# Two routed expert layers around a gated decayed linear-attention layer

A Trainium2 kernel in raw Bass, and a series of changes to it. Each change is traced through the code, then its result is given.

The kernel normalises 4096 token rows, routes each to one of 8 experts, and uses indirect DMAs from the Pool queue to sort the rows into slot tiles in DRAM, 23 tiles per unit and two units per layer. For each expert pass the SP queue loads slots into a 24-entry ring and weights into `w1_ring`; the tensor engine transposes and multiplies, the scalar and vector engines apply bias and ReLU, the vector engine adds the residual, and Pool scatters the result to `x1` or `out`. Between the two expert passes, nine attention turns run with a state carried from step to step, and the first steps' normalisation is hooked into the end of the first expert pass. Every engine has its own program, and counted semaphores such as `xT_copied`, `relu_a`, `y_done`, `xn_done` and `xnT_ready` order buffers and PSUM banks between them.

## The inputs

The reference program's inputs, by name, type and shape:

~~~text
L0_attn_x: float32 [4, 1024, 128]
L0_attn_Wq: float32 [128, 128]
L0_attn_Wk: float32 [128, 128]
L0_attn_Wv: float32 [128, 128]
L0_attn_Wo: float32 [128, 128]
L0_attn_gamma: float32 [128]
L0_attn_beta: float32 [128]
L0_attn_Wg1: float32 [128, 8]
L0_attn_Wg2: float32 [8, 128]
L0_ffn_Wr: float32 [8, 128]
L0_ffn_br: float32 [8]
L0_ffn_W1: float32 [8, 512, 128]
L0_ffn_b1: float32 [8, 512]
L0_ffn_W2: float32 [8, 128, 512]
L0_ffn_b2: float32 [8, 128]
~~~

## The kernel

This version passes the check below. Parts that the changes do not touch are left out, as marked.

~~~python
from collections import namedtuple
from contextlib import ExitStack
import numpy as np
import concourse.bass as bass
from concourse import mybir
F32 = mybir.dt.float32
BF16 = mybir.dt.bfloat16
I32 = mybir.dt.int32
ALU = mybir.AluOpType
ACT = mybir.ActivationFunctionType
AX_X = mybir.AxisListType.X
P = 128
BATCH, SEQ, D = 4, 1024, 128
STEPS = SEQ // P
TOKEN_TILES = BATCH * STEPS
EXPERTS, FF = 8, 512
FB = FF // P
GROUPS = 2
GROUP_STEPS = STEPS // GROUPS
GROUP_TILES = TOKEN_TILES // GROUPS
SLOT_TILES = GROUP_TILES + EXPERTS - 1
LAYER_TILES = GROUPS * SLOT_TILES
LAYERS = 2
UNITS = LAYERS * GROUPS
NO_TOKEN = BATCH * SEQ
HEADS = 16
HD = D // HEADS
PAIRS = HEADS // 2
UH = HD * HD
UW = HEADS * UH
EPS = 1e-5
ROW = 272
ID_AT = 2 * D
RING = 24
W1_BUFS = 4
LOAD_SEMS = 8
SCATTER_SEMS = 12
IN_FLIGHT = 2
ROUND = 1.5 * 2.0 ** 23
RSQRT_MAGIC = float(0x5F3759DF + 0x00800000)
ROOT_3_8 = float(np.sqrt(3 / 8))
CONST = {}
_at = 0
for _name, _width in (("ident", P), ("carry_mask", P), ("decay_q", P), ("decay_k", P), ("decay_c", 1),
# ... lines 45 to 48 left out
CONST_W = _at
Step = namedtuple("Step", "n par")
BIAS_W = FF + D
def step(k):
    return Step(k, k % 2)
def wait(eng, sem, value):
    if value > 0:
        eng.wait_ge(sem, value)
class Chain:
    def __init__(self, eng, sem):
        self.eng, self.sem, self.k = eng, sem, 0
    def link(self, ins):
        self.k += 1
        ins.then_inc(self.sem, 1)
        self.eng.wait_ge(self.sem, self.k)
def build(nc, x, w1t, bias, w2t, wrt, br, wqkv, wg1t, wg2, wo, gamma, beta, decay, const, out):
    with ExitStack() as ctx:
        def sb(name, shape, dt=F32):
            return ctx.enter_context(nc.sbuf_tensor(name, shape, dt))
        def pb(name, shape=(P, 512)):
            return ctx.enter_context(nc.psum_tensor(name, list(shape), F32))
        def sem(name):
            return ctx.enter_context(nc.semaphore(name))
        slots_in = [nc.dram_tensor(f"slots_in{u}", (SLOT_TILES * P, ROW), F32, kind="Internal").ap() for u in range(UNITS)]
        x1 = nc.dram_tensor("x1", (BATCH * SEQ, D), F32, kind="Internal").ap()
        rows = sb("rows", [P, TOKEN_TILES * ROW])
        ring = sb("ring", [P, RING * ROW])
        w1_ring = [sb(f"w1_ring{i}", [P, FF]) for i in range(W1_BUFS)]
        w2_sb = sb("w2_sb", [P, EXPERTS * FF])
        b1_rows = sb("b1_rows", [EXPERTS, FF])
        b1_t = sb("b1_t", [P, EXPERTS * FB])
        b2_sb = sb("b2_sb", [P, EXPERTS * D])
        b1_cur = [sb(f"b1_cur{i}", [P, FB]) for i in range(2)]
        slot_xT = [sb(f"slot_xT{i}", [P, P]) for i in range(2)]
# ... lines 83 to 129 left out
        AHEAD, OUTPUT, ROUTED = 0, BATCH, 2 * BATCH
        LN_W = max(3 * BATCH, GROUP_TILES)
# ... lines 132 to 136 left out
        def cst(name, rows_=P):
            a, w = CONST[name]
            return const_sb[0:rows_, a:a + w]
        ident = cst("ident")
        onehot = cst("upper")
        per_batch = lambda ap, w=D: ap.rearrange("p (b d) -> p b d", b=BATCH)
        rows_v = rows[:, :].rearrange("p (t w) -> p t w", w=ROW)
        row_of = lambda t: rows[:, t * ROW:(t + 1) * ROW]
        x_of = lambda t: rows[:, t * ROW:t * ROW + D]
        n_of = lambda t: rows[:, t * ROW + D:t * ROW + 2 * D]
        x_of_step = lambda s: rows_v[:, s * BATCH:(s + 1) * BATCH, 0:D]
        in_ring = lambda G, lo=0, hi=ROW: ring[:, G % RING * ROW + lo:G % RING * ROW + hi]
        ids_in_ring = lambda G: in_ring(G, ID_AT, ID_AT + 1).bitcast(I32)
        x_loaded = [sem(f"x_loaded{c}") for c in range(STEPS)]
        const_loaded, decay_loaded = sem("const_loaded"), sem("decay_loaded")
        router_loaded, attn_w_loaded = sem("router_loaded"), sem("attn_w_loaded")
# ... lines 153 to 159 left out
        logits_added0 = [sem(f"logits_added0_{g}") for g in range(GROUPS)]
        ln_chain0 = [sem(f"ln_chain0_{g}") for g in range(GROUPS)]
        route_chain, onehot_ready, counts_ready, counts_read, slots_known, owners_known = (
            by_unit("route_chain"), by_unit("onehot_ready"), by_unit("counts_ready"), by_unit("counts_read"),
            by_unit("slots_known"), by_unit("owners_known"))
        rows_sorted = by_unit("rows_sorted")
        odd_rows_sorted = {u: sem(f"odd_rows_sorted{u}") for u in range(UNITS) if u % GROUPS == 1}
        slot_loaded = [sem(f"slot_loaded{r}") for r in range(LOAD_SEMS)]
        scattered = [sem(f"scattered{r}") for r in range(SCATTER_SEMS)]
        w1_loaded = [sem(f"w1_loaded{r}") for r in range(W1_BUFS)]
        xT_ready, xT_copied, b1_copied = sem("xT_ready"), sem("xT_copied"), sem("b1_copied")
        up_a, up_b, relu_a, relu_b = sem("up_a"), sem("up_b"), sem("relu_a"), sem("relu_b")
        down_done, biased, y_done = sem("down_done"), sem("biased"), sem("y_done")
        ln_chain, ln_ready, xn_done, xnT_ready, xnT_copied = (
            sem("ln_chain"), sem("ln_ready"), sem("xn_done"), sem("xnT_ready"), sem("xnT_copied"))
        qkv_ready, qkv_done, gate_ready, gate_done = sem("qkv_ready"), sem("qkv_done"), sem("gate_ready"), sem("gate_done")
        outer_done, kd_done, qT_ready, qdT_done = sem("outer_done"), sem("kd_done"), sem("qT_ready"), sem("qdT_done")
# ... lines 177 to 179 left out
        on_done, onT_ready, onT_copied, gated, wo_ready, res_done = (
            sem("on_done"), sem("onT_ready"), sem("onT_copied"), sem("gated"),
            sem("wo_ready"), sem("res_done"))
        b2_halved, carry_aged = sem("b2_halved"), sem("carry_aged")
        delta_masked = sem("delta_masked")
        first_outer_done, table_loaded = sem("first_outer_done"), sem("table_loaded")
        WARM0, WARM1 = 3, 4
        TURNS = range(-1, STEPS)
        ln_turn = lambda k: max(k + 1, 0)
        EARLY_SCATTERS = 6
        ROUTE_TURN = GROUP_STEPS - 1 + 3
        xT_bank, bank_a, bank_b, y_bank = bank[0], bank[1], bank[2], bank[6]
        counts_bank = bank[5]
        router_bank = [bank[4], bank[7]]
        SMALL = 11
        wait_scattered = lambda eng, G: eng.wait_ge(scattered[G % SCATTER_SEMS], 16 * (G // SCATTER_SEMS + 1))
        layer_of = lambda G: G // LAYER_TILES
        unit_of = lambda G: G // SLOT_TILES
# ... lines 198 to 209 left out
        def _(sp):
            by_step = lambda ap: ap.rearrange("(b c p) d -> p c b d", b=BATCH, p=P)
            x_v, x1_v = by_step(x), by_step(x1)
            for c in range(STEPS):
                sp.dma_start(x_of_step(c), x_v[:, c]).then_inc(x_loaded[c], 16)
            def fill_slots(u):
                sp.dma_start(slots_in[u].rearrange("(p t) w -> p t w", p=P),
                             fill[:, :].unsqueeze(1).to_broadcast([P, SLOT_TILES, ROW])).then_inc(slots_filled[u], 16)
            sp.wait_ge(fill_ready, 3)
            fill_slots(0)
            fill_slots(1)
            def load_slot(G):
                u = unit_of(G)
                if first_of_unit(G):
                    if u % GROUPS == 1:
                        sp.wait_ge(rows_sorted[u], 16 * GROUP_TILES // 2)
                        sp.wait_ge(odd_rows_sorted[u], 16 * GROUP_TILES // 2)
                    else:
                        sp.wait_ge(rows_sorted[u], 16 * GROUP_TILES)
                if G >= RING:
                    wait_scattered(sp, G - RING)
                at = (G - u * SLOT_TILES) * P
                sp.dma_start(in_ring(G), slots_in[u][at:at + P, :]).then_inc(slot_loaded[G % LOAD_SEMS], 16)
            def load_w1(G):
                if first_of_unit(G):
                    sp.wait_ge(owners_known[unit_of(G)], 1)
                k = G % LAYER_TILES
                e = sp.value_load(owner_ff[0:1, k:k + 1], min_val=0, max_val=(EXPERTS - 1) * FF)
                wait(sp, up_b, G - W1_BUFS + 1)
                sp.dma_start(w1_ring[G % W1_BUFS][:, :], w1t[:, bass.ds(e, FF)]).then_inc(w1_loaded[G % W1_BUFS], 16)
            def load_x1(c):
                sp.dma_start(x_of_step(c), x1_v[:, c]).then_inc(x_loaded[c], 16)
            SLOTS_AHEAD, W1_AHEAD, X1_AT = 6, 3, 32
            def loads(first, end, hooks):
                for G in range(first - SLOTS_AHEAD, end):
                    if G in hooks:
# ... lines 246 to 250 left out
            def first_group_back():
                for G in range(SLOT_TILES):
                    wait_scattered(sp, G)
                for c in range(GROUP_STEPS):
                    load_x1(c)
            loads(0, LAYER_TILES, {X1_AT: first_group_back})
            for G in range(SLOT_TILES, LAYER_TILES):
                wait_scattered(sp, G)
            for c in range(GROUP_STEPS, STEPS):
                load_x1(c)
# ... lines 261 to 263 left out
            for G in range(LAYERS * LAYER_TILES - SCATTER_SEMS, LAYERS * LAYER_TILES):
                wait_scattered(sp, G)
        @block.gpsimd
        def _(pool):
            pool.memset(fill[:, 0:ID_AT], 0.0).then_inc(fill_ready, 1)
            pool.memset(fill[:, ID_AT + 1:ROW], 0.0).then_inc(fill_ready, 1)
            pool.memset(fill[:, ID_AT:ID_AT + 1].bitcast(I32), NO_TOKEN).then_inc(fill_ready, 1)
            pool.memset(rows_v[:, :, ID_AT + 1:ROW], 0.0).then_inc(ids_ready, 1)
            pool.memset(carry[:, :], 0.0).then_inc(carry_done, 1)
            def sort_rows(u):
                pool.wait_ge(rows_kept, (u + 1) * GROUP_STEPS)
                pool.wait_ge(ids_ready, 2)
                pool.wait_ge(slots_known[u], 1)
                pool.wait_ge(slots_filled[u], 16)
                for t in range(GROUP_TILES):
                    done = odd_rows_sorted[u] if u % GROUPS == 1 and t % 2 == 1 else rows_sorted[u]
                    if u % GROUPS == 1:
                        wait(pool, done, 16 * (t // 2))
                    pool.indirect_dma_start(
                        slots_in[u], bass.IndirectOffsetOnAxis(ap=slot_of[u][:, t:t + 1], axis=0),
                        row_of(u % GROUPS * GROUP_TILES + t), None).then_inc(done, 16)
            def scatter(first, end):
                for G in range(first, end):
                    pool.wait_ge(y_done, G + 1)
                    if G >= IN_FLIGHT:
                        wait_scattered(pool, G - IN_FLIGHT)
                    pool.indirect_dma_start(
                        x1 if layer_of(G) == 0 else out, bass.IndirectOffsetOnAxis(ap=ids_in_ring(G), axis=0),
                        in_ring(G, 0, D), None, bounds_check=NO_TOKEN - 1,
                        oob_is_err=False).then_inc(scattered[G % SCATTER_SEMS], 16)
            def decay_keys(n):
                pool.wait_ge(qkv_done, BATCH * (n + 1))
                wait(pool, delta_ready, n - 1)
                pool.tensor_tensor(per_batch(kd[n % 2][:, :]),
                                   qkv[n % 2][:, :].rearrange("p (b w) -> p b w", b=BATCH)[:, :, D:2 * D],
                                   cst("decay_k").unsqueeze(1).to_broadcast([P, BATCH, D]), ALU.mult).then_inc(kd_done, 1)
            def update_carry(n):
                pool.wait_ge(delta_copied, n + 1)
                pool.tensor_tensor(per_batch(carry_new[:, :]), per_batch(carry_new[:, :]),
                                   cst("carry_mask").unsqueeze(1).to_broadcast([P, BATCH, D]),
                                   ALU.mult).then_inc(delta_masked, 1)
                pool.wait_ge(delta_masked, n + 1)
                pool.wait_ge(carry_aged, n + 1)
                pool.tensor_tensor(carry[:, :], carry[:, :], carry_new[:, :], ALU.add).then_inc(carry_done, 1)
            def outer_products(n):
                pool.wait_ge(qkv_done, BATCH * (n + 1))
                wait(pool, state_ready, PAIRS * (n - 1))
                for h in range(2):
                    if n > 0 or h > 0:
# ... lines 313 to 329 left out
        def _(act):
            act.dma_start(const_sb[:, :], const).then_inc(const_loaded, 16)
            act.dma_start(wr_sb[:, :], wrt).then_inc(router_loaded, 16)
            act.dma_start(br_sb[:, :], br.partition_broadcast(P)).then_inc(router_loaded, 16)
# ... lines 334 to 351 left out
            def route_copy(r, par, src):
                act.wait_ge(rnT_ready, r + 1)
                wait(act, logits_ready, r - 1)
                nc.scalar.activation(rnT[par][:, :], src[:, :], ACT.Copy).then_inc(rnT_copied, 1)
            def expert_pass(l, between):
                base, end = l * LAYER_TILES, (l + 1) * LAYER_TILES
                def copy_xT(G):
                    act.wait_ge(xT_ready, G + 1)
                    wait(act, up_b, G - 1)
                    nc.scalar.activation(slot_xT[G % 2][:, :], xT_bank[:, 0:P], ACT.Copy).then_inc(xT_copied, 1)
                def copy_b1(G):
                    if first_of_unit(G):
                        act.wait_ge(owners_known[unit_of(G)], 1)
                    e = act.value_load(owner_fb[0:1, G - base:G - base + 1], min_val=0, max_val=(EXPERTS - 1) * FB)
                    wait(act, relu_b, G - 1)
                    wait(act, relu_a, G - 1)
                    nc.scalar.activation(b1_cur[G % 2][:, :], b1_t[:, bass.ds(e, FB)], ACT.Copy).then_inc(b1_copied, 1)
                def relu_first(G):
                    act.wait_ge(up_a, G + 1)
                    act.wait_ge(b1_copied, G + 1)
                    wait(act, down_done, G - 1)
                    for f in range(2):
                        last = nc.scalar.activation(hT_a[G % 2][:, f * P:(f + 1) * P], bank_a[:, f * P:(f + 1) * P], ACT.Relu,
                                                    bias=b1_cur[G % 2][:, f:f + 1])
                    last.then_inc(relu_a, 1)
                for G in range(base - 1, end):
                    if G - base in between:
                        between[G - base]()
                    if G + 1 < end:
                        copy_b1(G + 1)
                        copy_xT(G + 1)
                    if G >= base:
                        relu_first(G)
            def attn_front(s):
                act.wait_ge(xnT_ready, s.n + 1)
                wait(act, gate_ready, s.n - 1)
                nc.scalar.activation(xnT[s.par][:, :], bank[5][:, :], ACT.Copy).then_inc(xnT_copied, 1)
                if s.n >= 2:
                    age_carry(s.n - 2)
# ... lines 391 to 400 left out
            def gate_tanh(s):
                act.wait_ge(gate_ready, s.n + 1)
                wait(act, gated, s.n - 1)
                nc.scalar.activation(gateT[s.par][:, :], bank[6][:, :], ACT.Tanh, scale=0.5).then_inc(gate_done, 1)
# ... lines 405 to 413 left out
            def normalise_routed(k):
                act.wait_ge(ln_ready, ln_turn(k) + 1)
                for b in range(BATCH):
                    t, col = (k - 2) * BATCH + b, ROUTED + b
                    last = nc.scalar.activation(n_of(t), x_of(t), ACT.Identity,
                                                bias=shift[k % 2][:, col:col + 1], scale=rstd[k % 2][:, col:col + 1])
                last.then_inc(rows_kept, 1)
            def age_carry(k):
                act.wait_ge(delta_ready, k + 1)
                act.wait_ge(carry_done, k + 1)
                act.wait_ge(inter_ready, k + 1)
                nc.scalar.activation(carry[:, :], carry[:, :], ACT.Copy, scale=cst("decay_c")).then_inc(carry_aged, 1)
                nc.scalar.activation(carry_new[:, :], bank[6][:, :], ACT.Copy).then_inc(delta_copied, 1)
            def normalise_ahead(n, par, col):
                wait(act, xnT_ready, n)
                normalise(xn, lambda b: x_of(n * BATCH + b), par, col, xn_done)
            def first_ahead(n):
                act.wait_ge(ln_ready, 1)
                normalise_ahead(n, 0, n * BATCH)
            def attention(k):
                if k + 1 < STEPS:
                    attn_front(step(k + 1))
                else:
                    age_carry(k - 1)
                if 0 <= k - 3:
                    route_copy(STEPS + k - 3, step(k - 3).par, bank[4])
                if k >= 0:
                    gate_tanh(step(k))
                    act.wait_ge(ln_ready, ln_turn(k) + 1)
                if 0 <= k - 1:
                    normalise_output(k)
                if 0 <= k - 1:
                    output_copy(k)
                if 0 <= k and k + 2 < STEPS:
                    normalise_ahead(k + 2, k % 2, AHEAD)
                if 0 <= k - 2:
                    normalise_routed(k)
            def normalise_step(r):
                for b in range(BATCH):
                    t, col = r * BATCH + b, (r - GROUP_STEPS) * BATCH + b
                    last = nc.scalar.activation(n_of(t), x_of(t), ACT.Identity, bias=shift[1][:, col:col + 1],
                                                scale=rstd[1][:, col:col + 1])
                last.then_inc(rows_kept, 1)
            act.wait_ge(table_loaded, 1)
            for r in range(GROUP_STEPS):
                route_copy(r, r % 2, bank[r % 2])
            act.wait_ge(ln_chain0[1], SMALL + 2)
            act.wait_ge(rows_kept, GROUP_STEPS)
            normalise_step(GROUP_STEPS)
            for r in range(GROUP_STEPS, STEPS):
# ... lines 464 to 466 left out
            act.wait_ge(wg_ready, 1)
            nc.scalar.activation(wg_sb[:, :], bank[7][:, 0:D], ACT.Copy)
            nc.scalar.activation(b1_t[:, :].rearrange("p (e f) -> p f e", f=FB),
                                 bank[7][:, D:D + EXPERTS * FB].rearrange("p (f e) -> p f e", f=FB),
                                 ACT.Copy).then_inc(wg_copied, 1)
            act.wait_ge(wg_copied, 1)
            expert_pass(0, {41: lambda: first_ahead(0), 44: lambda: first_ahead(1)})
            act.wait_ge(attn_w_loaded, 16 * 6)
            for k in TURNS:
                attention(k)
            expert_pass(1, {
                1: lambda: route_copy(STEPS + 5, 1, bank[4]), 2: lambda: normalise_output(8),
                3: lambda: output_copy(8), 4: lambda: normalise_routed(8),
# ... lines 480 to 482 left out
        def _(dve):
            def tile_stats(col, src, tiles=BATCH):
                for b in range(tiles):
                    last = nc.vector.bn_stats(st[:, col + b, :], src(b))
                return last
            def small(i, lo, hi, par, chain, base, ready):
                c = slice(lo, hi)
                stt = nc.vector.scalar_tensor_tensor
                dve.wait_ge(chain, base + i + 1)
                if i == 0:
                    nc.vector.tensor_tensor(mean2[:, c], st[:, c, 1], st[:, c, 4], ALU.add)
                    stt(out=var[:, c], in0=st[:, c, 2], scalar=D * EPS, in1=st[:, c, 5], op0=ALU.add, op1=ALU.add)
                    ins = nc.vector.tensor_tensor(tt[:, c], st[:, c, 1], st[:, c, 4], ALU.subtract)
                elif i == 1:
                    ins = nc.vector.tensor_tensor(uu[:, c], tt[:, c], tt[:, c], ALU.mult)
                elif i == 2:
                    ins = stt(out=var[:, c], in0=var[:, c], scalar=4.0 / D, in1=uu[:, c], op0=ALU.mult, op1=ALU.add)
                elif i == 3:
                    ins = nc.vector.tensor_scalar(yy[:, c].bitcast(I32), var[:, c].bitcast(I32), -0.5, RSQRT_MAGIC,
                                                  ALU.mult, ALU.add)
                elif i in (4, 7):
                    ins = nc.vector.tensor_tensor(tt[:, c], yy[:, c], yy[:, c], ALU.mult)
                elif i == 5:
                    ins = stt(out=uu[:, c], in0=tt[:, c], scalar=-0.5 / 4, in1=var[:, c], op0=ALU.mult, op1=ALU.mult)
                elif i == 6:
                    ins = stt(out=yy[:, c], in0=uu[:, c], scalar=1.5, in1=yy[:, c], op0=ALU.add, op1=ALU.mult)
                elif i == 8:
                    ins = stt(out=uu[:, c], in0=tt[:, c], scalar=ROOT_3_8 / 4, in1=var[:, c], op0=ALU.mult, op1=ALU.mult)
                elif i == 9:
                    ins = stt(out=tt[:, c], in0=uu[:, c], scalar=-10 / 8 / ROOT_3_8, in1=uu[:, c], op0=ALU.add, op1=ALU.mult)
                elif i == 10:
                    ins = stt(out=rstd[par][:, c], in0=tt[:, c], scalar=15 / 8, in1=yy[:, c], op0=ALU.add, op1=ALU.mult)
                else:
                    stt(out=shift[par][:, c], in0=mean2[:, c], scalar=-0.5, in1=rstd[par][:, c],
                        op0=ALU.mult, op1=ALU.mult).then_inc(ready, 1)
                    return
                ins.then_inc(chain, 1)
            def route_stats(g):
                for c in range(GROUP_STEPS):
                    r = g * GROUP_STEPS + c
                    dve.wait_ge(x_loaded[r], 16)
                    last = tile_stats(c * BATCH, lambda b: x_of(r * BATCH + b))
                last.then_inc(ln_chain0[g], 1)
                for i in range(SMALL + 1):
                    small(i, 0, GROUP_TILES, g, ln_chain0[g], 0, ln_chain0[g])
            def normalise_first_group():
                dve.wait_ge(ln_chain0[0], SMALL + 2)
                for t in range(GROUP_TILES):
                    ins = nc.vector.tensor_scalar(n_of(t), x_of(t), rstd[0][:, t:t + 1],
                                                  shift[0][:, t:t + 1], ALU.mult, ALU.add)
                    if t % BATCH == BATCH - 1:
                        ins.then_inc(rows_kept, 1)
            def add_router_bias(at, src, tiles, added):
                n = tiles * EXPERTS
                nc.vector.tensor_tensor(
                    logits[:, bass.ds(at, n)].rearrange("p (b e) -> p b e", e=EXPERTS),
                    src[:, 0:n].rearrange("p (b e) -> p b e", e=EXPERTS),
                    br_sb[:, :].unsqueeze(1).to_broadcast([P, tiles, EXPERTS]), ALU.add).then_inc(added, 1)
            chains = [Chain(dve, route_chain[u]) for u in range(UNITS)]
            n_counts = GROUP_TILES * EXPERTS
# ... lines 543 to 583 left out
            def route_owners(u):
# ... lines 585 to 593 left out
                nc.vector.tensor_scalar(owner_fb[:, part], owner_f[:, :], float(FB), None, ALU.mult)
                nc.vector.tensor_scalar(owner_ff[:, part], owner_f[:, :], float(FF), None, ALU.mult).then_inc(owners_known[u], 1)
            def route(u):
                for part in (route_choose, route_read_counts, route_count, route_place, route_owners):
                    part(u)
            def expert_pass(l, between):
                base, end = l * LAYER_TILES, (l + 1) * LAYER_TILES
                def add_b2(G):
                    if first_of_unit(G):
                        dve.wait_ge(owners_known[unit_of(G)], 1)
                    e = dve.value_load(owner_d[0:1, G - base:G - base + 1], min_val=0, max_val=(EXPERTS - 1) * D)
                    dve.wait_ge(slot_loaded[G % LOAD_SEMS], 16 * (G // LOAD_SEMS + 1))
                    nc.vector.tensor_tensor(in_ring(G, 0, D), in_ring(G, 0, D), b2_sb[:, bass.ds(e, D)], ALU.add).then_inc(biased, 1)
                def relu_second(G):
                    dve.wait_ge(up_b, G + 1)
                    dve.wait_ge(b1_copied, G + 1)
                    wait(dve, down_done, G - 1)
                    for f in range(2):
                        last = nc.vector.tensor_scalar(hT_b[G % 2][:, f * P:(f + 1) * P], bank_b[:, f * P:(f + 1) * P],
                                                       b1_cur[G % 2][:, 2 + f:3 + f], 0.0, ALU.add, ALU.max)
                    last.then_inc(relu_b, 1)
                def add_y(G):
                    dve.wait_ge(down_done, G + 1)
                    dve.wait_ge(biased, G + 1)
                    nc.vector.scalar_tensor_tensor(out=in_ring(G, 0, D), in0=y_bank[:, 0:D], scalar=0.5, in1=in_ring(G, 0, D),
                                                   op0=ALU.mult, op1=ALU.add).then_inc(y_done, 1)
                for G in range(base - 1, end + 1):
                    if G - base in between:
                        between[G - base]()
                    if G + 1 < end:
                        add_b2(G + 1)
                    if base <= G < end:
                        relu_second(G)
                    if G > base:
                        add_y(G - 1)
            def front(s):
                dve.wait_ge(qT_ready, s.n + 1)
                wait(dve, inter_ready, s.n - 1)
                nc.vector.tensor_tensor(per_batch(qdT[s.par][:, :]), per_batch(bank[5][:, :]),
                                        cst("decay_q").unsqueeze(1).to_broadcast([P, BATCH, P]),
                                        ALU.mult).then_inc(qdT_done, 1)
            def times_q(s, h):
                q_ = qkv[s.par][:, :].rearrange("p (b w) -> p b w", b=BATCH)
# ... lines 637 to 639 left out
                nc.vector.tensor_tensor(qS[h % 3][:, :].rearrange("p (b a e) -> p b a e", b=BATCH, e=HD),
                                        bank[h % 3][:, :].rearrange("p (b a e) -> p b a e", b=BATCH, e=HD),
                                        q2, ALU.mult).then_inc(qS_done, 1)
            def sum_d(s, h):
                dve.wait_ge(qS_done, PAIRS * s.n + h + 1)
                w = BATCH * 2 * HD
                nc.vector.tensor_reduce(o_in[:, h * w:(h + 1) * w].rearrange("p (a e) -> p a e", e=HD),
                                        qS[h % 3][:, :].rearrange("p (a d e) -> p a e d", d=HD, e=HD),
                                        AX_X, ALU.add).then_inc(o_in_done, 1)
            def join(s):
                dve.wait_ge(inter_ready, s.n + 1)
# ... lines 651 to 653 left out
                nc.vector.tensor_tensor(
                    o_all[:, :].rearrange("p (b h w) -> p b h w", b=BATCH, w=w2),
                    bank[7][:, :].rearrange("p (b h w) -> p b h w", b=BATCH, w=w2),
                    o_in[:, :].rearrange("p (h b w) -> p b h w", b=BATCH, w=w2), ALU.add).then_inc(o_done, 1)
            def gate(s):
                dve.wait_ge(onT_copied, s.n + 1)
                dve.wait_ge(gate_done, s.n + 1)
                wait(dve, wo_ready, s.n)
                nc.vector.scalar_tensor_tensor(out=o_gT[:, :], in0=gateT[s.par][:, :], scalar=1.0, in1=o_nT[:, :],
                                               op0=ALU.add, op1=ALU.mult).then_inc(gated, 1)
            def residual(s):
                dve.wait_ge(wo_ready, s.n + 1)
                nc.vector.scalar_tensor_tensor(out=x_of_step(s.n), in0=per_batch(bank[7][:, :]), scalar=0.5, in1=x_of_step(s.n),
                                               op0=ALU.mult, op1=ALU.add).then_inc(res_done, 1)
            res_tile = lambda s: lambda b: x_of(s * BATCH + b)
            def first_stats():
# ... lines 670 to 672 left out
                last.then_inc(ln_chain, 1)
            def turn_small(k, first, end, lo, hi):
                for i in range(first, end):
                    small(i, lo, hi, k % 2, ln_chain, ln_turn(k) * (SMALL + 1), ln_ready)
            def output_stats(k):
                dve.wait_ge(o_done, k)
                return tile_stats(OUTPUT, lambda b: o_all[:, b * D:(b + 1) * D])
# ... lines 680 to 683 left out
            def router_bias(s):
                dve.wait_ge(logits_ready, STEPS + s + 1)
                add_router_bias(s * BATCH * EXPERTS, bank[4], BATCH, logits_added)
# ... lines 687 to 691 left out
            def attention(k):
                here = step(k)
                if k >= 0:
                    cols = []
                    if k + 2 < STEPS:
                        dve.wait_ge(x_loaded[k + 2], 32)
                        last = tile_stats(AHEAD, res_tile(k + 2))
                        cols.append(AHEAD)
                    if 0 <= k - 1:
                        last = output_stats(k)
                        cols.append(OUTPUT)
                    times_q(here, 0)
                    if 0 <= k - 2:
                        residual_stats(k)
                        cols.append(ROUTED)
                    else:
                        last.then_inc(ln_chain, 1)
                    lo, hi = min(cols), max(cols) + BATCH
                    for h in range(PAIRS):
                        turn_small(k, 2 * h, min(2 * h + 1, SMALL + 1), lo, hi)
                        if h + 1 < PAIRS:
                            times_q(here, h + 1)
                        turn_small(k, 2 * h + 1, min(2 * h + 2, SMALL + 1), lo, hi)
                        sum_d(here, h)
                if k == -1:
                    first_outer()
                if k + 1 < STEPS:
                    front(step(k + 1))
                if 0 <= k:
                    join(here)
                if 0 <= k - 1:
                    gate(step(k - 1))
                if 0 <= k - 3:
                    router_bias(k - 3)
            dve.wait_ge(const_loaded, 16)
            nc.vector.tensor_copy(upper_bf[:, :], cst("upper"))
            nc.vector.tensor_copy(ones_bf[:, :], cst("ones")).then_inc(bf_ready, 1)
            nc.vector.tensor_copy(rows_v[:, :, ID_AT].bitcast(I32), cst("token")).then_inc(ids_ready, 1)
            dve.wait_ge(router_loaded, 32)
            route_stats(0)
# ... lines 732 to 737 left out
            dve.wait_ge(b2_loaded, 16)
            nc.vector.tensor_scalar(b2_sb[:, :], b2_sb[:, :], 0.5, None, ALU.mult).then_inc(b2_halved, 1)
            dve.wait_ge(b2_halved, 1)
            chain_at = lambda first, end: lambda: turn_small(-2, first, end, 0, 2 * BATCH)
# ... lines 742 to 753 left out
                13: lambda: route_place(3), 14: lambda: route_owners(3)})
        @block.tensor
        def _(pe):
            mm = nc.tensor.matmul
            def keep_warm(count):
                for _ in range(count):
                    for r in range(0, P, 32):
                        mm(bank[r // 32][:, :], ident[r:r + 32, :], const_sb[r:r + 32, 0:512], start=True, stop=True)
            def keep_warm_by_columns(count):
                for i in range(count):
                    for c in range(0, P, 32):
                        mm(bank[3][c:c + 32, 0:P], ident[:, 0:32], const_sb[:, 0:P], start=True, stop=True)
            def transpose4(dst, src, done):
                for b in range(BATCH):
                    last = nc.tensor.transpose(dst[:, b * P:(b + 1) * P], src(b), ident)
                last.then_inc(done, 1)
            def route_product(r, par, dst, at):
                pe.wait_ge(rnT_copied, r + 1)
                for b in range(BATCH):
                    last = mm(dst[:, at + b * EXPERTS:at + (b + 1) * EXPERTS], rnT[par][:, b * P:(b + 1) * P], wr_sb[:, :],
                              start=True, stop=True)
                last.then_inc(logits_ready, 1)
            def route_counts(u):
                pe.wait_ge(onehot_ready[u], 1)
                n = GROUP_TILES * EXPERTS
                mm(counts_bank[:, 0:n], upper_bf[:, :], onehot_bf[:, :], start=True, stop=True)
                mm(counts_bank[:, n:2 * n], ones_bf[:, :], onehot_bf[:, :], start=True, stop=True).then_inc(counts_ready[u], 1)
            def expert_pass(l, between):
                base, end = l * LAYER_TILES, (l + 1) * LAYER_TILES
                expert = {}
                def look_up(G):
                    if first_of_unit(G):
                        pe.wait_ge(owners_known[unit_of(G)], 1)
                    expert[G] = pe.value_load(owner_ff[0:1, G - base:G - base + 1], min_val=0, max_val=(EXPERTS - 1) * FF)
                def transpose_x(G):
                    pe.wait_ge(slot_loaded[G % LOAD_SEMS], 16 * (G // LOAD_SEMS + 1))
                    wait(pe, xT_copied, G)
                    nc.tensor.transpose(xT_bank[:, 0:P], in_ring(G, D, 2 * D), ident).then_inc(xT_ready, 1)
                def up(G):
                    pe.wait_ge(xT_copied, G + 1)
                    pe.wait_ge(w1_loaded[G % W1_BUFS], 16 * (G // W1_BUFS + 1))
                    for half, (to, before, done) in enumerate(((bank_a, relu_a, up_a), (bank_b, relu_b, up_b))):
                        wait(pe, before, G)
                        for f in range(2):
                            last = mm(to[:, f * P:(f + 1) * P], w1_ring[G % W1_BUFS][:, (2 * half + f) * P:(2 * half + f + 1) * P],
                                      slot_xT[G % 2][:, :], start=True, stop=True)
                        last.then_inc(done, 1)
                def down(G):
                    pe.wait_ge(relu_a, G + 1)
                    pe.wait_ge(relu_b, G + 1)
                    wait(pe, y_done, G)
                    for f in range(FB):
                        h = (hT_a, hT_b)[f // 2][G % 2]
                        last = mm(y_bank[:, 0:D], h[:, f % 2 * P:(f % 2 + 1) * P], w2_sb[:, bass.ds(expert[G] + f * D, D)],
                                  start=(f == 0), stop=(f == FB - 1))
                    last.then_inc(down_done, 1)
                for G in range(base - 1, end + 1):
                    if G + 1 < end:
                        transpose_x(G + 1)
                    if base <= G < end:
                        up(G)
                        look_up(G)
                    if G > base:
                        down(G - 1)
                    if G - base in between:
                        between[G - base]()
            def norm_transpose(s):
                pe.wait_ge(xn_done, BATCH * (s.n + 1))
                wait(pe, qdT_done, s.n)
                transpose4(bank[5], lambda b: xn[:, b * D:(b + 1) * D], xnT_ready)
            def project(s, b):
# ... lines 825 to 830 left out
                mm(bank[3 + b % 2][:, 0:3 * D], xnT[s.par][:, b * P:(b + 1) * P], wqkv_sb[:, :],
                   start=True, stop=True).then_inc(qkv_ready, 1)
            def gate_product(s):
                if s.n == 0:
                    pe.wait_ge(y_done, LAYER_TILES)
                wait(pe, delta_copied, s.n)
                mm(bank[6][:, :], wg_sb[:, :], xnT[s.par][:, :], start=True, stop=True).then_inc(gate_ready, 1)
            def state_product(s, h):
                if s.n == 0 and h == 0:
# ... lines 840 to 864 left out
            def q_transpose(s):
                pe.wait_ge(qkv_done, BATCH * (s.n + 1))
                transpose4(bank[5], lambda b: qkv[s.par][:, b * 3 * D:b * 3 * D + D], qT_ready)
# ... lines 868 to 871 left out
            def out_product(s):
                pe.wait_ge(gated, s.n + 1)
                pe.wait_ge(o_done, min(s.n + 2, STEPS))
                for b in range(BATCH):
                    last = mm(bank[7][:, b * D:(b + 1) * D], o_gT[:, b * P:(b + 1) * P], wo_sb[:, :], start=True, stop=True)
                last.then_inc(wo_ready, 1)
            def route_transpose(s):
                pe.wait_ge(rows_kept, STEPS + s.n + 1)
                wait(pe, logits_added, s.n)
                transpose4(bank[4], lambda b: n_of(s.n * BATCH + b), rnT_ready)
            def attention(k):
                cur, nxt = step(k), step(k + 1)
                has_cur, has_nxt = 0 <= k < STEPS, 0 <= k + 1 < STEPS
                for h in range(PAIRS):
                    if has_cur:
                        state_product(cur, h)
                    if h == 0 and 0 <= k - 2 < STEPS:
                        out_product(step(k - 2))
                    if has_nxt:
                        if h == 0 and k >= 0:
                            norm_transpose(nxt)
                        if 1 <= h <= BATCH:
                            project(nxt, h - 1)
                        if h == BATCH + 2:
                            q_transpose(nxt)
                    if has_cur and h == BATCH + 1:
                        gate_product(cur)
                    if 0 <= k - 3 and h == BATCH + 2:
                        route_transpose(step(k - 3))
                if has_cur:
                    inter_product(cur)
                    if k + 1 < STEPS:
                        carry_product(cur)
                if 0 <= k - 1 < STEPS:
                    out_transpose(step(k - 1))
                if 0 <= k - 3:
                    s = step(k - 3)
                    route_product(STEPS + s.n, s.par, bank[4], 0)
            pe.wait_ge(const_loaded, 16)
            keep_warm(WARM0)
            keep_warm_by_columns(WARM1)
            pe.wait_ge(router_loaded, 32)
            for g in range(GROUPS):
                for k in range(GROUP_STEPS + 1):
                    r = g * GROUP_STEPS + k
                    if k < GROUP_STEPS:
                        pe.wait_ge(rows_kept, r + 1)
                        wait(pe, rnT_copied, r - 1)
                        transpose4(bank[r % 2], lambda b: n_of(r * BATCH + b), rnT_ready)
# ... lines 921 to 931 left out
                last = nc.tensor.transpose(bank[7][:, D + f * EXPERTS:D + (f + 1) * EXPERTS], b1_rows[:, f * P:(f + 1) * P],
                                           ident[0:EXPERTS, 0:EXPERTS])
            last.then_inc(wg_ready, 1)
            pe.wait_ge(wg_copied, 1)
            pe.wait_ge(w2_loaded, 16)
            pe.wait_ge(rows_sorted[0], 16 * GROUP_TILES)
            keep_warm_by_columns(WARM1)
            expert_pass(0, {42: lambda: norm_transpose(step(0))})
            pe.wait_ge(decay_loaded, 16)
            for k in TURNS:
                attention(k)
                if k == ROUTE_TURN:
                    pe.wait_ge(qdT_done, k + 2)
                    route_counts(2)
# ... lines 946 to 955 left out
def head_slopes():
    start = 2.0 ** (-2.0 ** (-(np.log2(HEADS) - 3)))
    s = np.array([start * start ** i for i in range(HEADS)], dtype=np.float32)
    return (s * np.float32(1.0 + 1e-05)).astype(np.float64)
def constants():
# ... lines 961 to 965 left out
    parts = {
# ... lines 967 to 973 left out
        "not_first": np.tile((np.arange(EXPERTS * GROUP_TILES) % GROUP_TILES != 0)[None, :], (P, 1)),
        "prefer": np.tile((EXPERTS - np.arange(EXPERTS))[None, :], (P, 1)),
        "token": i[:, None] + P * (np.arange(STEPS)[:, None] + STEPS * np.arange(BATCH)[None, :]).reshape(1, -1),
        "slot_tile": np.tile(np.arange(SLOT_TILES)[None, :], (P, 1)),
# ... lines 978 to 980 left out
def kernel(**inputs):
# ... lines 982 to 1004 left out
    args = [nc.dram_tensor(k, v.shape, mybir.dt.from_np(v.dtype), kind="ExternalInput").ap() for k, v in arrays.items()]
    out = nc.dram_tensor("out_x", (BATCH * SEQ, D), F32, kind="ExternalOutput").ap()
# ... lines 1007 to 1010 left out
~~~

## The check

Each version is built for the chip and then run in the instruction-level simulator with its race detector on. The run must end, and the outputs must be finite and agree with the reference within bounds. A version can fail by a data race (a PSUM bank conflict among them), a semaphore race, a deadlock, NaN or inf, wrong values, a read of memory that it has not written, or a refusal by the build. The simulator fills memory that was never written with NaN and refuses most reads of bytes that still belong to an earlier tile.

## Change 1, to the kernel above

~~~diff
--- before.py
+++ after.py
@@ -35,7 +35,6 @@
 W1_BUFS = 4
 LOAD_SEMS = 8
 SCATTER_SEMS = 12
-IN_FLIGHT = 2
 ROUND = 1.5 * 2.0 ** 23
 RSQRT_MAGIC = float(0x5F3759DF + 0x00800000)
 ROOT_3_8 = float(np.sqrt(3 / 8))
@@ -163,7 +162,6 @@
             by_unit("route_chain"), by_unit("onehot_ready"), by_unit("counts_ready"), by_unit("counts_read"),
             by_unit("slots_known"), by_unit("owners_known"))
         rows_sorted = by_unit("rows_sorted")
-        odd_rows_sorted = {u: sem(f"odd_rows_sorted{u}") for u in range(UNITS) if u % GROUPS == 1}
         slot_loaded = [sem(f"slot_loaded{r}") for r in range(LOAD_SEMS)]
         scattered = [sem(f"scattered{r}") for r in range(SCATTER_SEMS)]
         w1_loaded = [sem(f"w1_loaded{r}") for r in range(W1_BUFS)]
@@ -183,7 +181,7 @@
         b2_halved, carry_aged = sem("b2_halved"), sem("carry_aged")
         delta_masked = sem("delta_masked")
         first_outer_done, table_loaded = sem("first_outer_done"), sem("table_loaded")
-        WARM0, WARM1 = 3, 4
+        WARM0, WARM1 = 6, 2
         TURNS = range(-1, STEPS)
         ln_turn = lambda k: max(k + 1, 0)
         EARLY_SCATTERS = 6
@@ -221,11 +219,7 @@
             def load_slot(G):
                 u = unit_of(G)
                 if first_of_unit(G):
-                    if u % GROUPS == 1:
-                        sp.wait_ge(rows_sorted[u], 16 * GROUP_TILES // 2)
-                        sp.wait_ge(odd_rows_sorted[u], 16 * GROUP_TILES // 2)
-                    else:
-                        sp.wait_ge(rows_sorted[u], 16 * GROUP_TILES)
+                    sp.wait_ge(rows_sorted[u], 16 * GROUP_TILES)
                 if G >= RING:
                     wait_scattered(sp, G - RING)
                 at = (G - u * SLOT_TILES) * P
@@ -276,17 +270,14 @@
                 pool.wait_ge(slots_known[u], 1)
                 pool.wait_ge(slots_filled[u], 16)
                 for t in range(GROUP_TILES):
-                    done = odd_rows_sorted[u] if u % GROUPS == 1 and t % 2 == 1 else rows_sorted[u]
-                    if u % GROUPS == 1:
-                        wait(pool, done, 16 * (t // 2))
                     pool.indirect_dma_start(
                         slots_in[u], bass.IndirectOffsetOnAxis(ap=slot_of[u][:, t:t + 1], axis=0),
-                        row_of(u % GROUPS * GROUP_TILES + t), None).then_inc(done, 16)
+                        row_of(u % GROUPS * GROUP_TILES + t), None).then_inc(rows_sorted[u], 16)
             def scatter(first, end):
                 for G in range(first, end):
                     pool.wait_ge(y_done, G + 1)
-                    if G >= IN_FLIGHT:
-                        wait_scattered(pool, G - IN_FLIGHT)
+                    if G >= SCATTER_SEMS:
+                        wait_scattered(pool, G - SCATTER_SEMS)
                     pool.indirect_dma_start(
                         x1 if layer_of(G) == 0 else out, bass.IndirectOffsetOnAxis(ap=ids_in_ring(G), axis=0),
                         in_ring(G, 0, D), None, bounds_check=NO_TOKEN - 1,
@@ -470,7 +461,7 @@
                                  bank[7][:, D:D + EXPERTS * FB].rearrange("p (f e) -> p f e", f=FB),
                                  ACT.Copy).then_inc(wg_copied, 1)
             act.wait_ge(wg_copied, 1)
-            expert_pass(0, {41: lambda: first_ahead(0), 44: lambda: first_ahead(1)})
+            expert_pass(0, {41: lambda: first_ahead(0), 43: lambda: first_ahead(1)})
             act.wait_ge(attn_w_loaded, 16 * 6)
             for k in TURNS:
                 attention(k)
@@ -757,12 +748,7 @@
             mm = nc.tensor.matmul
             def keep_warm(count):
                 for _ in range(count):
-                    for r in range(0, P, 32):
-                        mm(bank[r // 32][:, :], ident[r:r + 32, :], const_sb[r:r + 32, 0:512], start=True, stop=True)
-            def keep_warm_by_columns(count):
-                for i in range(count):
-                    for c in range(0, P, 32):
-                        mm(bank[3][c:c + 32, 0:P], ident[:, 0:32], const_sb[:, 0:P], start=True, stop=True)
+                    mm(bank[3][:, :], ident, const_sb[:, 0:512], start=True, stop=True)
             def transpose4(dst, src, done):
                 for b in range(BATCH):
                     last = nc.tensor.transpose(dst[:, b * P:(b + 1) * P], src(b), ident)
@@ -909,7 +895,6 @@
                     route_product(STEPS + s.n, s.par, bank[4], 0)
             pe.wait_ge(const_loaded, 16)
             keep_warm(WARM0)
-            keep_warm_by_columns(WARM1)
             pe.wait_ge(router_loaded, 32)
             for g in range(GROUPS):
                 for k in range(GROUP_STEPS + 1):
@@ -935,7 +920,7 @@
             pe.wait_ge(wg_copied, 1)
             pe.wait_ge(w2_loaded, 16)
             pe.wait_ge(rows_sorted[0], 16 * GROUP_TILES)
-            keep_warm_by_columns(WARM1)
+            keep_warm(WARM1)
             expert_pass(0, {42: lambda: norm_transpose(step(0))})
             pe.wait_ge(decay_loaded, 16)
             for k in TURNS:
~~~

The change drops `IN_FLIGHT` and `odd_rows_sorted`, so more indirect DMAs may be outstanding, makes `keep_warm` full-array matmuls into `bank[3]`, and moves `first_ahead(1)` from hook 44 to 43. Two things are to be checked: whether each count awaited on `rows_sorted` and `scattered` implies that the transfers it covers have landed, and whether `xnT_ready` can reach 1 while `first_ahead(1)` holds the scalar queue at 43.

`sort_rows` issues `GROUP_TILES` = 16 indirect DMAs per unit, each adding 16 to `rows_sorted[u]`, which ends at 256. `load_slot` and the tensor engine wait for `16 * GROUP_TILES` = 256. The Trainium skill's page "DMA: Bandwidth & Descriptors" says that a partial count on a shared semaphore does not show which transfer landed. Here the whole sum is awaited, so all 16 have landed.

Scatter G uses semaphore G % 12, and `wait_scattered(pool, G - SCATTER_SEMS)` holds it until the previous user of that semaphore has its full 16. One transfer per semaphore is open, so `16 * (G // SCATTER_SEMS + 1)` does cover tile G.

`first_ahead(1)` needs `xnT_ready` at 1 from `norm_transpose(step(0))` at tensor hook 42. Ahead of that hook stand `transpose_x(43)`, `up(42)` and `down(41)`, which need `xT_copied` at 43 and `relu_a` at 42. `copy_xT(42)` and `relu_first(41)` supply them in scalar iteration 41, and `first_ahead(0)` fills `xn` at hook 41. All of it precedes scalar hook 43, so the wait is met.

Verdict: it passes the check.

Result: the version passed the check.

## Change 2, on top of change 1

~~~diff
--- before.py
+++ after.py
@@ -461,7 +461,7 @@
                                  bank[7][:, D:D + EXPERTS * FB].rearrange("p (f e) -> p f e", f=FB),
                                  ACT.Copy).then_inc(wg_copied, 1)
             act.wait_ge(wg_copied, 1)
-            expert_pass(0, {41: lambda: first_ahead(0), 43: lambda: first_ahead(1)})
+            expert_pass(0, {41: lambda: first_ahead(0), 44: lambda: first_ahead(1)})
             act.wait_ge(attn_w_loaded, 16 * 6)
             for k in TURNS:
                 attention(k)
@@ -921,7 +921,7 @@
             pe.wait_ge(w2_loaded, 16)
             pe.wait_ge(rows_sorted[0], 16 * GROUP_TILES)
             keep_warm(WARM1)
-            expert_pass(0, {42: lambda: norm_transpose(step(0))})
+            expert_pass(0, {45: lambda: norm_transpose(step(0))})
             pe.wait_ge(decay_loaded, 16)
             for k in TURNS:
                 attention(k)
~~~

The change moves `first_ahead(1)` from hook 43 to 44 on the scalar engine and `norm_transpose(step(0))` from hook 42 to 45 on the tensor engine. Two things are to be checked: whether `norm_transpose(step(0))` writes `bank[5]` only after earlier readers of that bank are done, and whether the tensor engine can reach hook 45 without any `copy_xT` queued behind `first_ahead(1)`.

`counts_bank` is `bank[5]`: `route_counts` writes it and the vector engine reads it in `route_read_counts`, which `route` lists before `route_owners`. `look_up` holds the tensor engine on `owners_known[0]` at tile 0 and on `owners_known[1]` at tile 23, both raised in `route_owners`. The expert pass uses `bank[0]`, `bank[1]`, `bank[2]` and `bank[6]`. By hook 45 the counts have been read, so the bank is free.

On the scalar engine, `first_ahead(1)` stands at the top of iteration 44 and waits for `xnT_ready` at 1. Tiles 0 to 44 have been copied by then, so `xT_copied` is 45; `copy_xT(45)` and `relu_first(44)` are queued behind the wait.

On the tensor engine, hook 45 ends iteration 45, after `up(45)` and `down(44)`. `up(45)` opens with `pe.wait_ge(xT_copied, G + 1)`, a wait for 46, and the 46th increment is `copy_xT(45)`. That copy waits behind `first_ahead(1)`, which waits for `norm_transpose(step(0))`, which stands behind `up(45)`. `xnT_ready` stays at 0 and `xT_copied` at 45, so neither queue moves.

Verdict: it deadlocks.

Result: the version deadlocked.

~~~text
DeadlockException: Deadlock detected!
simulate(): machine quiescent with 9 timeline(s) still parked — deadlock:
  Core 0: PE waits for ACT, ACT waits for PE.
  Core 0: PE is stuck at I-10461 (EventSemaphore, just before kernel.py:784): xT_copied (Sem186) is 45 and must be >= 46. ACT I-3443 (Activation, kernel.py:352) would add 1, but comes 11 instructions after I-3421, where ACT is stuck; 46 more instructions would add to it.
  Core 0: ACT is stuck at I-3421 (Activation, kernel.py:340): xnT_ready (Sem198) is 0 and must be >= 1. PE I-10509 (Matmult, kernel.py:754) would add 1, but comes 20 instructions after I-10461, where PE is stuck; 7 more instructions would add to it.
[cut]
~~~

## Change 3, on top of change 1

~~~diff
--- before.py
+++ after.py
@@ -461,7 +461,7 @@
                                  bank[7][:, D:D + EXPERTS * FB].rearrange("p (f e) -> p f e", f=FB),
                                  ACT.Copy).then_inc(wg_copied, 1)
             act.wait_ge(wg_copied, 1)
-            expert_pass(0, {41: lambda: first_ahead(0), 43: lambda: first_ahead(1)})
+            expert_pass(0, {41: lambda: first_ahead(0), 44: lambda: first_ahead(1)})
             act.wait_ge(attn_w_loaded, 16 * 6)
             for k in TURNS:
                 attention(k)
@@ -748,7 +748,12 @@
             mm = nc.tensor.matmul
             def keep_warm(count):
                 for _ in range(count):
-                    mm(bank[3][:, :], ident, const_sb[:, 0:512], start=True, stop=True)
+                    for r in range(0, P, 32):
+                        mm(bank[r // 32][:, :], ident[r:r + 32, :], const_sb[r:r + 32, 0:512], start=True, stop=True)
+            def keep_warm_by_columns(count):
+                for i in range(count):
+                    for c in range(0, P, 32):
+                        mm(bank[3][c:c + 32, 0:P], ident[:, 0:32], const_sb[:, 0:P], start=True, stop=True)
             def transpose4(dst, src, done):
                 for b in range(BATCH):
                     last = nc.tensor.transpose(dst[:, b * P:(b + 1) * P], src(b), ident)
@@ -895,6 +900,7 @@
                     route_product(STEPS + s.n, s.par, bank[4], 0)
             pe.wait_ge(const_loaded, 16)
             keep_warm(WARM0)
+            keep_warm_by_columns(WARM1)
             pe.wait_ge(router_loaded, 32)
             for g in range(GROUPS):
                 for k in range(GROUP_STEPS + 1):
@@ -920,7 +926,7 @@
             pe.wait_ge(wg_copied, 1)
             pe.wait_ge(w2_loaded, 16)
             pe.wait_ge(rows_sorted[0], 16 * GROUP_TILES)
-            keep_warm(WARM1)
+            keep_warm_by_columns(WARM1)
             expert_pass(0, {42: lambda: norm_transpose(step(0))})
             pe.wait_ge(decay_loaded, 16)
             for k in TURNS:
~~~

The change moves `first_ahead(1)` to hook 44, splits `keep_warm` into four 32-row matmuls into `bank[0]` to `bank[3]`, and adds `keep_warm_by_columns` at both warm-up points. Two things are to be checked: whether every warm-up matmul has a legal tile position and a bank region no other engine is using, and whether `norm_transpose(step(0))` can complete while `first_ahead(1)` waits at hook 44.

`keep_warm` takes stationary and moving rows from `r:r + 32` with r = 0, 32, 64, 96, legal row tiles, and sends each to `bank[r // 32]`, 512 fp32 columns or one bank. `keep_warm_by_columns` writes partitions `c:c + 32` of `bank[3]`, four legal column tiles. The Trainium skill's page "PSUM — Partial Sum Buffer" lets column tiles share a bank on disjoint partitions at the same time and forbids row tiles to access one bank at the same time; the row tiles have separate banks.

The first warm-up precedes every router transpose on the tensor queue, and the scalar reads wait on `rnT_ready`, raised later. The second writes only `bank[3]`. Router work uses `bank[r % 2]`, `router_bank` 4 and 7 and `counts_bank` 5, and `project` fills `bank[3]` in the later attention turns. No region is contested.

Tensor hook 42 follows `transpose_x(43)`, `up(42)` and `down(41)`. They need `xT_copied` at 43 and `relu_a` at 42, from scalar iteration 41, and `xn_done` at 4 comes from `first_ahead(0)` at hook 41. Hook 44 is three iterations later, so `xnT_ready` reaches 1 without it.

Verdict: it passes the check.

Result: the version passed the check.

## Change 4, on top of change 1

~~~diff
--- before.py
+++ after.py
@@ -262,11 +262,10 @@
             pool.memset(fill[:, 0:ID_AT], 0.0).then_inc(fill_ready, 1)
             pool.memset(fill[:, ID_AT + 1:ROW], 0.0).then_inc(fill_ready, 1)
             pool.memset(fill[:, ID_AT:ID_AT + 1].bitcast(I32), NO_TOKEN).then_inc(fill_ready, 1)
-            pool.memset(rows_v[:, :, ID_AT + 1:ROW], 0.0).then_inc(ids_ready, 1)
             pool.memset(carry[:, :], 0.0).then_inc(carry_done, 1)
             def sort_rows(u):
                 pool.wait_ge(rows_kept, (u + 1) * GROUP_STEPS)
-                pool.wait_ge(ids_ready, 2)
+                pool.wait_ge(ids_ready, 1)
                 pool.wait_ge(slots_known[u], 1)
                 pool.wait_ge(slots_filled[u], 16)
                 for t in range(GROUP_TILES):
~~~

The change removes the memset of columns `ID_AT + 1` to `ROW` of `rows_v` and lowers the `ids_ready` count awaited in `sort_rows` from 2 to 1. Two things are to be checked: whether `ids_ready` at 1 guarantees that the token ids are in place, and whether every column of `row_of` that the indirect DMA in `sort_rows` reads has been written.

The vector engine's `nc.vector.tensor_copy(rows_v[:, :, ID_AT].bitcast(I32), cst("token")).then_inc(ids_ready, 1)` writes the ids of all 32 tiles. The removed Pool memset carried the other `ids_ready` increment, so the value 1 now comes from the token copy itself. The ids are in place before `sort_rows` passes its wait.

`row_of(t)` spans `ROW` = 272 columns of `rows`. The `x_loaded` transfers write columns 0 to 127 through `x_of_step`, the normalising instructions write 128 to 255 through `n_of`, and the token copy writes column `ID_AT` = 256. The removed line wrote `ID_AT + 1:ROW`, columns 257 to 271, which is 15 columns or 60 bytes of every row.

The first indirect DMA of `sort_rows(0)` takes the whole of `row_of(0)` as its source, padding included, so it reads bytes of `rows` that were never written. The printed ring readers use `0:D`, `D:2 * D` and `ID_AT`, and the padding enters no arithmetic. The simulator refuses the read at that transfer.

Verdict: it reads memory that it has not written, or goes out of bounds.

Result: the version read memory that it had not written, or went out of bounds.

~~~text
RuntimeError: Attempt to read data for sbuf tensor rows (id: 6) accessed memory that's partially uninitialized
~~~

## Change 5, on top of change 1

~~~diff
--- before.py
+++ after.py
@@ -461,7 +461,7 @@
                                  bank[7][:, D:D + EXPERTS * FB].rearrange("p (f e) -> p f e", f=FB),
                                  ACT.Copy).then_inc(wg_copied, 1)
             act.wait_ge(wg_copied, 1)
-            expert_pass(0, {41: lambda: first_ahead(0), 43: lambda: first_ahead(1)})
+            expert_pass(0, {41: lambda: first_ahead(0), 44: lambda: first_ahead(1)})
             act.wait_ge(attn_w_loaded, 16 * 6)
             for k in TURNS:
                 attention(k)
~~~

The change moves `first_ahead(1)` from hook 43 to hook 44 of the scalar engine's first `expert_pass`. Two things are to be checked: whether the tensor engine can run `norm_transpose(step(0))` at hook 42 with only scalar work issued before hook 44, and whether `xn` for step 1 is written after step 0's transpose has read it and before step 1's transpose.

Tensor hook 42 closes iteration 42, after `transpose_x(43)`, `up(42)` and `down(41)`. The first two need `xT_copied` at 43, which `copy_xT(42)` gives; `up(42)` and `down(41)` need `relu_a` at 42, which `relu_first(41)` gives. Both are in scalar iteration 41. `norm_transpose(step(0))` then waits for `xn_done` at `BATCH` = 4, filled by `first_ahead(0)` at scalar hook 41. Iterations 42 and 43 of the scalar engine lie between that work and hook 44, so nothing the transposes need is queued behind `first_ahead(1)`.

At hook 44, `normalise_ahead(1, 0, BATCH)` performs `wait(act, xnT_ready, n)` with n = 1. `xnT_ready` rides on the last of step 0's four transposes, and matmuls complete in program order, so all of step 0's reads of `xn` are over before step 1 overwrites it.

Step 1's transposes come in tensor turn 0 and wait for `xn_done` at 8. The next rewrite, `normalise_ahead(2, ...)`, waits for `xnT_ready` at 2, raised by those transposes. Each step's rows stay in `xn` until they have been read.

Verdict: it passes the check.

Result: the version passed the check.
